# A change to a kernel

A Trainium2 kernel in Tile for eight cores. Each change is traced through the code before it is run; then its result is given, and at the end why.

## The inputs

From the reference program:

~~~python
kernel_name = 'mk_prb_d1_jaxref_r8_6e9a6e'
~~~

The reference program's inputs, by name, type and shape, before any split over the cores:

~~~text
L0_attn_x: bfloat16 [16, 256, 256]
L0_attn_wq: bfloat16 [256, 256]
L0_attn_wk: bfloat16 [256, 256]
L0_attn_wv: bfloat16 [256, 256]
L0_attn_wo: bfloat16 [256, 256]
L0_attn_fq1_w: bfloat16 [16, 16]
L0_attn_fq1_b: bfloat16 [16]
L0_attn_fq2_w: bfloat16 [16, 16]
L0_attn_fq2_b: bfloat16 [16]
L0_attn_fk1_w: bfloat16 [16, 16]
L0_attn_fk1_b: bfloat16 [16]
L0_attn_fk2_w: bfloat16 [16, 16]
L0_attn_fk2_b: bfloat16 [16]
L0_attn_norm_w: bfloat16 [16]
L0_ffn_router_w: bfloat16 [8, 256]
L0_ffn_gate_w: bfloat16 [8, 512, 256]
L0_ffn_up_w: bfloat16 [8, 512, 256]
L0_ffn_down_w: bfloat16 [8, 256, 512]
~~~

## The kernel

This version passes the check below.

~~~python
from contextlib import ExitStack
from concourse import mybir
BF = mybir.dt.bfloat16
F32 = mybir.dt.float32
ALU = mybir.AluOpType
ACTF = mybir.ActivationFunctionType
AX = mybir.AxisListType
ENG = mybir.EngineType
ALL = ("core_a", "core_b", "hbm")
GROUPS = [list(range(8))]
CAP = 128
def input_shard_spec():
    return {
        "L0_attn_x": (ALL, None, None),
        "L0_ffn_gate_w": (ALL, None, None),
        "L0_ffn_up_w": (ALL, None, None),
        "L0_ffn_down_w": (ALL, None, None),
    }
def kernel(tc, ins, outs):
    nc = tc.nc
    V, S, G, T = nc.vector, nc.scalar, nc.gpsimd, nc.tensor
    x, out = ins["L0_attn_x"], outs[0]
    with tc.sbuf_pool(name="cst", bufs=1) as cp, tc.sbuf_pool(name="rot", bufs=2) as rp, tc.psum_pool(
        name="ps", bufs=4
    ) as pp, ExitStack() as es:
        order = es.enter_context(ExitStack())
        order.enter_context(tc.manual_schedule(engines={ENG.PE, ENG.DVE, ENG.Activation, ENG.Pool, ENG.SP}))
        def mm(shape, dt=F32):
            return pp.tile(shape, dt, name="mm", tag="mm", bufs=7)
        def sb(name, shape, dt=BF):
            return cp.tile(shape, dt, name=name)
        gw = sb("gw", [128, 4, 256])
        uw = sb("uw", [128, 4, 256])
        dw = sb("dw", [128, 2, 512])
        xs = sb("xs", [128, 4, 256])
        wn = sb("wn", [128, 4, 2, 256])
        fw = sb("fw", [16, 4, 16])
        fb = sb("fb", [16, 5])
        rw = sb("rw", [8, 256])
        nc.sync.dma_start(
            out=xs[:].rearrange("p (b s) d -> p b s d", b=2), in_=x[:, :, :].rearrange("b (s p) d -> p b s d", p=128)
        )
        S.dma_start(out=uw[:], in_=ins["L0_ffn_up_w"][0].rearrange("(a p) h -> p a h", p=128))
        nc.sync.dma_start(out=gw[:], in_=ins["L0_ffn_gate_w"][0].rearrange("(a p) h -> p a h", p=128))
        nc.sync.dma_start(out=rw[:], in_=ins["L0_ffn_router_w"][:, :])
        for i, n in enumerate(["fq1", "fq2", "fk1", "fk2"]):
            nc.sync.dma_start(out=fw[:, i, :], in_=ins[f"L0_attn_{n}_w"][:, :])
        for i, n in ((2, "wv"), (1, "wk"), (0, "wq"), (3, "wo")):
            (nc.sync if i == 3 else S).dma_start(
                out=wn[:, i], in_=ins[f"L0_attn_{n}"][:, :].rearrange("(a p) d -> p a d", p=128)
            )
        ones = sb("ones", [128, 128])
        ident = sb("ident", [128, 128])
        rep = sb("rep", [16, 128])
        bd = sb("bd", [128, 128])
        bdq = sb("bdq", [128, 128])
        cmask = sb("cmask", [128, 64])
        upper = sb("upper", [128, 128])
        em4 = sb("em4", [128, 4], F32)
        emask = sb("emask", [128, 2], F32)
        lmask = sb("lmask", [128, 8, 8], F32)
        mhalf = sb("mhalf", [128, 32], F32)
        slot = sb("slot", [128, CAP])
        V.memset(ones[:], 1.0)
        V.memset(mhalf[:], -0.5)
        V.memset(em4[:], 1.0)
        V.memset(lmask[:], 1.0)
        def asel(o, i, pat, op, base, cm):
            G.affine_select(out=o, in_=i, pattern=pat, compare_op=op, fill=0.0, base=base, channel_multiplier=cm)
        asel(ident[:], ones[:], [[1, 128]], ALU.is_equal, 0, -1)
        G.dma_start(out=dw[:], in_=ins["L0_ffn_down_w"][0].rearrange("(a p) h -> p a h", p=128))
        for i, n in enumerate(["fq1_b", "fq2_b", "fk1_b", "fk2_b", "norm_w"]):
            G.dma_start(out=fb[:, i : i + 1], in_=ins[f"L0_attn_{n}"][:].unsqueeze(1))
        asel(rep[:], ones[0:16, :], [[0, 8], [1, 16]], ALU.is_equal, 0, -1)
        def late_constants():
            asel(bd[:], ones[:], [[-16, 8], [0, 16]], ALU.is_ge, 0, 1)
            asel(bd[:], bd[:], [[16, 8], [0, 16]], ALU.is_ge, 15, -1)
            asel(lmask[:], lmask[:], [[1, 8], [-1, 8]], ALU.is_gt, 0, 0)
            asel(upper[:], ones[:], [[1, 128]], ALU.is_gt, 0, -1)
            G.iota(slot[:], pattern=[[1, CAP]], base=1, channel_multiplier=0, allow_small_or_imprecise_dtypes=True)
            asel(em4[:], em4[:], [[-32, 4]], ALU.is_ge, 0, 1)
            asel(em4[:], em4[:], [[32, 4]], ALU.is_ge, 15, -1)
            for a in range(2):
                asel(cmask[a * 64 : a * 64 + 64, :], ones[a * 64 : a * 64 + 64, 0:64], [[1, 64]], ALU.is_ge, 0, -1)
        gum = sb("gum", [128, 4, 512])
        dm = sb("dm", [128, 4, 256])
        gua = sb("gua", [128, 8, 4, 512])
        da = sb("da", [128, 8, 4, 256])
        osb = sb("osb", [128, 4, 256])
        oall = [sb(f"oall{i}", [128, 8, 256]) for i in range(8)]
        most = sb("most", [16, 1], F32)
        mosts = sb("mosts", [16, 8, 1], F32)
        def busy(n):
            ps = mm([128, 128])
            for _ in range(n):
                T.matmul(ps[:], lhsT=ones[:], rhs=ones[:], start=True, stop=True)
        st = sb("st", [128, 4, 6], F32)
        mv = sb("mv", [128, 4, 2], F32)
        rs = sb("rs", [128, 4], F32)
        nm = sb("nm", [128, 4], F32)
        nr = sb("nr", [128, 4], F32)
        xn = sb("xn", [128, 4, 256])
        xT = sb("xT", [128, 2, 512])
        xnT = sb("xnT", [128, 2, 512])
        rwT = sb("rwT", [128, 2, 8])
        sw = sb("sw", [128, 8], F32)
        lg = sb("lg", [128, 4, 8], F32)
        pr = sb("pr", [128, 4, 8], F32)
        wk = sb("wk", [128, 4, 8], F32)
        wkb = sb("wkb", [128, 4, 8])
        keep = sb("keep", [128, 4, 8])
        slots = sb("slots", [128, 4, 8])
        mx = sb("mx", [128, 4], F32)
        sm = sb("sm", [128, 4], F32)
        gt = sb("gt", [128, 4, 8, 8], F32)
        eq = sb("eq", [128, 4, 8, 8], F32)
        def transposed(dst, src, eng):
            for k in range(2):
                ps = mm([128, 512], BF)
                for t in range(4):
                    T.transpose(ps[:, t * 128 : t * 128 + 128], src[:, t, k * 128 : k * 128 + 128], ident[:])
                eng[k](dst[:, k, :], ps[:])
        busy(22)
        for t in range(4):
            V.bn_stats(st[:, t, :], xs[:, t, :])
        for t in range(4):
            V.bn_aggr(mv[:, t, :], st[:, t, :])
        V.tensor_scalar_add(rs[:], mv[:, :, 1], 1e-5)
        G.tensor_tensor(out=rs[:], in0=rs[:], in1=mhalf[:, 0:4], op=ALU.pow)
        V.tensor_scalar_mul(nm[:], mv[:, :, 0], -1.0)
        transposed(xT, xs, (S.copy, V.tensor_copy))
        for w, src in enumerate((gw, uw)):
            for k in range(2):
                ps = mm([128, 512], BF)
                for a in range(4):
                    T.transpose(ps[:, a * 128 : a * 128 + 128], src[:, a, k * 128 : k * 128 + 128], ident[:])
                (V.tensor_copy if k else S.copy)(gum[:, w * 2 + k, :], ps[:])
        for c in range(2):
            ps = mm([128, 2, 256], BF)
            for a in range(2):
                for k in range(2):
                    T.transpose(
                        ps[:, a, k * 128 : k * 128 + 128],
                        dw[:, k, (2 * c + a) * 128 : (2 * c + a) * 128 + 128],
                        ident[:],
                    )
            (V.tensor_copy if c else S.copy)(dm[:, 2 * c : 2 * c + 2, :], ps[:])
        cc = es.enter_context(
            tc.collective(
                replica_groups=GROUPS, shared_outs=[gua[:], da[:], mosts[:]] + [o[:] for o in oall], sems=11
            )
        )
        def gather(dst, src, sem):
            i = cc.remote_dma_broadcast_einops(dst, src, remote_sem=sem, repeat="R p f -> S p R f")
            cc.wait_inc(sem, i, acquire=[dst])
        gather(gua[:].rearrange("p r a f -> p r (a f)"), gum[:].rearrange("p a f -> p (a f)"), cc.sems[0])
        gather(da[:].rearrange("p r a f -> p r (a f)"), dm[:].rearrange("p a f -> p (a f)"), cc.sems[1])
        ps = mm([128, 2, 8], BF)
        for k in range(2):
            T.transpose(ps[:, k, :], rw[:, k * 128 : k * 128 + 128], ident[0:8, 0:8])
        V.tensor_copy(rwT[:], ps[:])
        busy(6)
        psw = mm([128, 8])
        for k in range(2):
            T.matmul(psw[:], lhsT=ones[:], rhs=rwT[:, k], start=k == 0, stop=k == 1)
        psl = mm([128, 4, 8])
        for t in range(4):
            for k in range(2):
                T.matmul(psl[:, t], lhsT=xT[:, k, t * 128 : t * 128 + 128], rhs=rwT[:, k], start=k == 0, stop=k == 1)
        V.tensor_copy(sw[:], psw[:])
        def wide(a):
            return a.unsqueeze(2).broadcast_to([128, 4, 8])
        def center():
            for t in range(4):
                V.scalar_tensor_tensor(lg[:, t], sw[:], nm[:, t : t + 1], psl[:, t], op0=ALU.mult, op1=ALU.add)
        def choose(b):
            ts = slice(2 * b, 2 * b + 2)
            p, g, q = pr[:, ts], gt[:, ts], eq[:, ts]
            pj = p.unsqueeze(2).broadcast_to([128, 2, 8, 8])
            pe = p.unsqueeze(3).broadcast_to([128, 2, 8, 8])
            lm = lmask[:].unsqueeze(1).broadcast_to([128, 2, 8, 8])
            return [
                lambda: V.tensor_tensor(out=q, in0=pj, in1=pe, op=ALU.is_equal),
                lambda: V.tensor_tensor(out=g, in0=pj, in1=pe, op=ALU.is_gt),
                lambda: V.tensor_tensor(out=q, in0=q, in1=lm, op=ALU.mult),
                lambda: V.tensor_tensor(out=g, in0=g, in1=q, op=ALU.add),
                lambda: V.tensor_tensor(out=g, in0=g, in1=pj, op=ALU.mult),
                lambda: V.tensor_reduce(out=wk[:, ts], in_=g, axis=AX.X, op=ALU.add),
                lambda: V.tensor_single_scalar(keep[:, ts], wk[:, ts], 0.9, op=ALU.is_le),
                lambda: enlist(b),
                lambda: V.tensor_tensor(out=wkb[:, ts], in0=keep[:, ts], in1=p, op=ALU.mult),
            ]
        def enlist(b):
            ps = mm([128, 2, 8])
            for t in range(2):
                T.matmul(ps[:, t], lhsT=upper[:], rhs=keep[:, 2 * b + t], start=True, stop=t == 0)
            T.matmul(ps[:, 1], lhsT=ones[:], rhs=keep[:, 2 * b], start=False, stop=True)
            ts = slice(2 * b, 2 * b + 2)
            V.scalar_tensor_tensor(slots[:, ts], ps[:], 1.0, keep[:, ts], op0=ALU.add, op1=ALU.mult)
        chain = iter(
            [
                center,
                lambda: V.tensor_tensor(out=lg[:], in0=lg[:], in1=wide(rs[:]), op=ALU.mult),
                lambda: V.tensor_reduce(out=mx[:], in_=lg[:], axis=AX.X, op=ALU.max),
                lambda: V.tensor_tensor(out=lg[:], in0=lg[:], in1=wide(mx[:]), op=ALU.subtract),
                lambda: S.activation(pr[:], lg[:], ACTF.Exp),
                lambda: V.tensor_reduce(out=sm[:], in_=pr[:], axis=AX.X, op=ALU.add),
                lambda: V.reciprocal(sm[:], sm[:]),
                lambda: V.tensor_tensor(out=pr[:], in0=pr[:], in1=wide(sm[:]), op=ALU.mult),
                *choose(0),
                *choose(1),
            ]
        )
        def router(n):
            for _ in range(n):
                next(chain)()
        frep = sb("frep", [16, 4, 8, 16])
        fbd = sb("fbd", [128, 4, 128])
        bias = sb("bias", [128, 5], F32)
        wt = sb("wt", [128, 5, 2, 256])
        wot = sb("wot", [128, 2, 256])
        q = sb("q", [128, 2, 512])
        kk = sb("kk", [128, 2, 512])
        qeo = sb("qeo", [128, 2, 2, 512])
        kt = sb("kt", [128, 4, 256])
        def fold(i):
            wi, f = ((0, 0), (0, 1), (1, 2), (1, 3), (2, None))[i]
            ps = mm([128, 2, 256])
            for k in range(2):
                for g in range(2):
                    T.matmul(
                        ps[:, k, g * 128 : g * 128 + 128],
                        lhsT=wn[:, wi, g, k * 128 : k * 128 + 128],
                        rhs=ident[:] if f is None else fbd[:, f],
                        start=True,
                        stop=True,
                    )
            S.copy(wt[:, i], ps[:])
        def project(dst, b, g):
            pa, pb = mm([128, 512]), mm([128, 512])
            for pt, i in ((pa, b), (pb, b + 1)):
                for k in range(2):
                    T.matmul(
                        pt[:],
                        lhsT=wt[:, i, k, g * 128 : g * 128 + 128],
                        rhs=xnT[:, k, :],
                        start=k == 0,
                        stop=k == 1,
                    )
            t1 = rp.tile([128, 512], BF, name="t1")
            S.activation(t1[:], pa[:], ACTF.Identity, bias=bias[:, b : b + 1])
            V.scalar_tensor_tensor(dst[:, g], pb[:], bias[:, b + 1 : b + 2], t1[:], op0=ALU.add, op1=ALU.mult)
        def values(t):
            ps = mm([128, 16, 16])
            for k in range(2):
                T.matmul(ps[:], lhsT=xnT[:, k, t * 128 : t * 128 + 128], rhs=wt[:, 4, k], start=k == 0, stop=k == 1)
            S.copy(vb[0:64, t, :, 0, :], ps[0:64])
            S.copy(vb[64:128, t, :, 1, :], ps[64:128])
        over = sb("over", [1, 1], mybir.dt.int32)
        def longest():
            ps = mm([16, 2, 8])
            for t in range(4):
                T.matmul(ps[:, t // 2], lhsT=ones[:, 0:16], rhs=keep[:, t], start=t % 2 == 0, stop=t % 2 == 1)
            V.tensor_reduce(out=most[:], in_=ps[:], axis=AX.XY, op=ALU.max)
            gather(mosts[:], most[:], cc.sems[10])
        def overflow():
            V.tensor_reduce(out=over[:], in_=mosts[0:1], axis=AX.XY, op=ALU.max)
        hot = sb("hot", [128, 4, 8, CAP])
        spread = sb("spread", [CAP, 4, 8, 128])
        xe = sb("xe", [128, 2, 8, 2, CAP])
        ws = sb("ws", [CAP, 2, 8], F32)
        def mark(ids, t):
            V.tensor_tensor(
                out=hot[:, t],
                in0=ids[:].unsqueeze(1).broadcast_to([128, 8, CAP]),
                in1=slots[:, t].unsqueeze(2).broadcast_to([128, 8, CAP]),
                op=ALU.is_equal,
            )
        def route_x(b, e):
            ps = mm([128, 2, 2, CAP])
            for d in range(2):
                for k in range(2):
                    for t in range(2):
                        T.matmul(
                            ps[:, d, k],
                            lhsT=xn[:, 2 * b + t, k * 128 : k * 128 + 128],
                            rhs=hot[:, 2 * b + t, e + d],
                            start=t == 0,
                            stop=t == 1,
                        )
            (V.tensor_copy if e % 4 == 2 else S.copy)(xe[:, b, e : e + 2], ps[:])
        def route_w(b):
            ps = mm([CAP, 8])
            for e in range(8):
                for t in range(2):
                    T.matmul(
                        ps[:, e : e + 1],
                        lhsT=hot[:, 2 * b + t, e],
                        rhs=wkb[:, 2 * b + t, e : e + 1],
                        start=t == 0,
                        stop=t == 1,
                    )
            V.tensor_copy(ws[:, b], ps[:])
        def route_y(b):
            for t in range(2 * b, 2 * b + 2):
                ps = mm([CAP, 8, 128], BF)
                for e in range(8):
                    T.transpose(ps[:, e], hot[:, t, e], ident[:])
                (V.tensor_copy if t % 2 else S.copy)(spread[:, t], ps[:])
        oT = sb("oT", [128, 2, 512])
        kvs = sb("kvs", [128, 2, 2, 3, 128])
        sT = sb("sT", [128, 2, 4, 2, 2, 2, 64])
        def states(b):
            for g in range(2):
                ps = mm([128, 3, 8, 16])
                for j in range(3):
                    for i in range(j + 1):
                        t, a = 2 * b + i // 2, i % 2
                        T.matmul(
                            ps[:, j],
                            lhsT=kt[:, t, g * 128 : g * 128 + 128],
                            rhs=vb[:, t, g * 8 : g * 8 + 8, a, :],
                            start=i == 0,
                            stop=i == j,
                        )
                V.tensor_tensor(
                    out=kvs[:, b, g],
                    in0=ps[:].rearrange("p j h e -> p j (h e)"),
                    in1=bd[:].unsqueeze(1).broadcast_to([128, 3, 128]),
                    op=ALU.mult,
                )
        def scores(b, half):
            pss = {r: mm([128, 2, 2, 2, 64]) for r in (2 * half, 2 * half + 1)}
            for tt in range(2):
                for g in range(2):
                    for a in range(2):
                        c0 = (2 * b + tt) * 128 + a * 64
                        for r in pss:
                            T.matmul(
                                pss[r][a * 64 : a * 64 + 64, tt, g],
                                lhsT=kk[r * 32 : r * 32 + 32, g, c0 : c0 + 64],
                                rhs=qeo[r * 32 : r * 32 + 32, g, :, c0 : c0 + 64],
                                start=True,
                                stop=True,
                            )
            for r in pss:
                V.tensor_tensor(
                    out=sT[:, b, r].rearrange("p a b c f -> p (a b c) f"),
                    in0=pss[r][:].rearrange("p a b c f -> p (a b c) f"),
                    in1=cmask[:].unsqueeze(1).broadcast_to([128, 8, 64]),
                    op=ALU.mult,
                )
        def heads(b):
            po = mm([128, 2, 16, 16])
            for tt in range(2):
                rows = po[tt * 64 : tt * 64 + 64]
                t = 2 * b + tt
                first = True
                for a in range(2):
                    j = 2 * tt + a
                    if j == 0:
                        continue
                    for g in range(2):
                        c0 = t * 128 + a * 64
                        T.matmul(
                            rows[:, a, g * 8 : g * 8 + 8],
                            lhsT=q[:, g, c0 : c0 + 64],
                            rhs=kvs[:, b, g, j - 1],
                            start=first,
                            stop=False,
                            skip_group_check=True,
                        )
                        first = False
                for h in range(16):
                    p, par = h // 2, h % 2
                    T.matmul(
                        rows[:, :, h, :],
                        lhsT=sT[:, b, p % 4, tt, p // 4, par, :],
                        rhs=vb[:, t, h],
                        start=False,
                        stop=h == 15,
                        skip_group_check=True,
                    )
            sq = rp.tile([128, 32, 16], F32, name="sq")
            ob = rp.tile([128, 32, 16], F32, name="ob")
            ms = rp.tile([128, 32], F32, name="ms")
            on = rp.tile([128, 2, 256], BF, name="on")
            pv = po[:].rearrange("p a h e -> p (a h) e")
            S.activation(sq[:], pv, ACTF.Square, scale=0.25)
            S.copy(ob[:], pv)
            V.tensor_reduce(out=ms[:], in_=sq[:], axis=AX.X, op=ALU.add)
            V.tensor_scalar_add(ms[:], ms[:], 1e-5)
            G.tensor_tensor(out=ms[:], in0=ms[:], in1=mhalf[:], op=ALU.pow)
            G.tensor_tensor(
                out=on[:].rearrange("p a (h e) -> p (a h) e", e=16),
                in0=ob[:],
                in1=ms[:].unsqueeze(2).broadcast_to([128, 32, 16]),
                op=ALU.mult,
            )
            return on
        def turn(b, on):
            ps = mm([128, 2, 2, 128], BF)
            for k in range(2):
                for a in range(2):
                    T.transpose(ps[:, k, a], on[:, a, k * 128 : k * 128 + 128], ident[:])
            for k in range(2):
                dst = oT[:, k, b * 256 : b * 256 + 256].rearrange("p (t a c) -> p a t c", t=2, a=2)
                V.tensor_copy(dst, ps[:, k].rearrange("p a (t c) -> p a t c", t=2))
        def hidden(b, e):
            pg, pu = mm([128, 4, CAP]), mm([128, 4, CAP])
            for pt, o in ((pg, 0), (pu, 2)):
                for i in range(4):
                    for k in range(2):
                        T.matmul(
                            pt[:, i],
                            lhsT=gua[:, e, o + k, i * 128 : i * 128 + 128],
                            rhs=xe[:, b, e, k],
                            start=k == 0,
                            stop=k == 1,
                        )
            sg = rp.tile([128, 4, CAP], BF, name="sg")
            h = rp.tile([128, 4, CAP], BF, name="h", bufs=4)
            S.activation(sg[:], pg[:], ACTF.Silu)
            V.tensor_tensor(out=h[:], in0=pu[:], in1=sg[:], op=ALU.mult)
            return h
        def down(b, e, h):
            py = mm([CAP, 256])
            for i in range(4):
                T.matmul(py[:], lhsT=h[:, i], rhs=da[:, e, i], start=i == 0, stop=i == 3)
            y = rp.tile([CAP, 256], BF, name="y", bufs=5)
            S.activation(y[:], py[:], ACTF.Copy, scale=ws[:, b, e : e + 1])
            return y
        def scatter(b, e, y, acc):
            for t in range(2):
                T.matmul(
                    acc[:, t],
                    lhsT=spread[:, 2 * b + t, e],
                    rhs=y[:],
                    start=e == 0 and t == 0,
                    stop=e == 7,
                    skip_group_check=True,
                )
        def experts(b, after=()):
            acc = pp.tile([128, 2, 256], F32, name="acc", tag="acc", bufs=1)
            hs, ys = {}, {}
            back, lag = (2, 4) if after and b == 0 else (1, 2)
            for i in range(8 + lag):
                if i < 8:
                    hs[i] = hidden(b, i)
                if 0 <= i - back < 8:
                    ys[i - back] = down(b, i - back, hs[i - back])
                if 0 <= i - lag:
                    scatter(b, i - lag, ys[i - lag], acc)
                for at, fn in after:
                    if at == i:
                        fn(acc)
            return acc
        def silu_table():
            one = sb("one", [1, 1], F32)
            S.activation(one[:], ones[0:1, 0:1], ACTF.Silu)
        def center_x(t):
            if t == 2:
                S.activation(xn[:, t], xs[:, t], ACTF.Identity, bias=nr[:, t : t + 1], scale=rs[:, t : t + 1])
            else:
                (G if t == 3 else V).tensor_scalar(
                    xn[:, t], xs[:, t], nm[:, t : t + 1], rs[:, t : t + 1], op0=ALU.add, op1=ALU.mult
                )
        vb = sb("vb", [128, 4, 16, 2, 16])
        V.tensor_copy(frep[:], fw[:].unsqueeze(2).broadcast_to([16, 4, 8, 16]))
        router(1)
        fold(4)
        psf = mm([128, 4, 128])
        for i in range(4):
            T.matmul(psf[:, i], lhsT=frep[:, i].rearrange("p a b -> p (a b)"), rhs=rep[:], start=True, stop=True)
        busy(30)
        V.tensor_tensor(out=nr[:], in0=nm[:], in1=rs[:], op=ALU.mult)
        for t in (3, 2, 0):
            center_x(t)
        late_constants()
        G.memset(vb[:], 0.0)
        router(2)
        router(2)
        silu_table()
        center_x(1)
        V.tensor_tensor(
            out=fbd[:, 1:4], in0=psf[:, 1:4], in1=bd[:].unsqueeze(1).broadcast_to([128, 3, 128]), op=ALU.mult
        )
        router(1)
        V.tensor_scalar_mul(bdq[:], bd[:], 0.25)
        router(1)
        transposed(xnT, xn, (S.copy, V.tensor_copy))
        router(1)
        V.tensor_tensor(out=fbd[:, 0], in0=psf[:, 0], in1=bdq[:], op=ALU.mult)
        fold(2)
        fold(3)
        router(4)
        ps = mm([128, 5])
        T.matmul(ps[:], lhsT=rep[:], rhs=fb[:], start=True, stop=True)
        V.tensor_copy(bias[:], ps[:])
        router(1)
        V.tensor_scalar_mul(bias[:, 0:1], bias[:, 0:1], 0.25)
        router(2)
        project(kk, 2, 0)
        router(1)
        mark(slot, 0)
        router(1)
        mark(slot, 1)
        values(0)
        values(1)
        project(kk, 2, 1)
        values(2)
        values(3)
        fold(0)
        fold(1)
        V.tensor_reduce(out=emask[:, 0:1], in_=em4[:], axis=AX.X, op=ALU.add)
        V.tensor_scalar(emask[:, 1:2], emask[:, 0:1], -1.0, 1.0, op0=ALU.mult, op1=ALU.add)
        def queries(g):
            project(q, 0, g)
            for par in range(2):
                V.tensor_scalar_mul(qeo[:, g, par], q[:, g], emask[:, par : par + 1])
        def keys(t):
            ps = mm([128, 2, 256], BF)
            for d in range(2):
                for g in range(2):
                    c0 = (t + d) * 128
                    T.transpose(ps[:, d, g * 128 : g * 128 + 128], kk[:, g, c0 : c0 + 128], ident[:])
            (V.tensor_copy if t else S.copy)(kt[:, t : t + 2], ps[:])
        for e in range(0, 8, 2):
            route_x(0, e)
        route_w(0)
        def weights_o():
            ps = mm([128, 2, 256], BF)
            for k in range(2):
                for o in range(2):
                    T.transpose(ps[:, k, o * 128 : o * 128 + 128], wn[:, 3, o, k * 128 : k * 128 + 128], ident[:])
            S.activation(wot[:], ps[:], ACTF.Copy, scale=bias[:, 4:5])
        on = {}
        def attend(b):
            on[b] = heads(b)
        ov = out[:, :, :].rearrange("(r b) (s p) d -> p b r s d", r=8, p=128)
        def project_out(b, acc, first):
            for t in range(2):
                for k in range(2):
                    T.matmul(
                        acc[:, t],
                        lhsT=oT[:, k, (2 * b + t) * 128 : (2 * b + t) * 128 + 128],
                        rhs=wot[:, k],
                        start=first and k == 0 and t == 0,
                        stop=False,
                        skip_group_check=True,
                    )
                T.matmul(
                    acc[:, t], lhsT=ident[:], rhs=xs[:, 2 * b + t], start=False, stop=first, skip_group_check=True
                )
        part = sb("part", [128, 2, 256], F32)
        def finish_first():
            ps = mm([128, 2, 256])
            project_out(0, ps, True)
            V.tensor_tensor(out=osb[:, 0:2], in0=ps[:], in1=part[:], op=ALU.add)
            for t in range(2):
                send(t, t)
        def send(t, o):
            gather(oall[o][:], osb[:, t], cc.sems[2 + o])
            for r in range(2):
                nc.sync.dma_start(
                    out=ov[:, t // 2, 4 * r : 4 * r + 4, t % 2], in_=oall[o][:, 4 * r : 4 * r + 4]
                )
        acc = experts(
            0,
            (
                (0, lambda _: queries(0)),
                (0, lambda _: router(3)),
                (1, lambda _: queries(1)),
                (1, lambda _: keys(0)),
                (1, lambda _: router(4)),
                (2, lambda _: route_y(0)),
                (2, lambda _: router(2)),
                (2, lambda _: keys(2)),
                (3, lambda _: mark(slot, 2)),
                (3, lambda _: states(0)),
                (4, lambda _: mark(slot, 3)),
                (4, lambda _: scores(0, 0)),
                (5, lambda _: scores(0, 1)),
                (5, lambda _: route_x(1, 0)),
                (6, lambda _: attend(0)),
                (6, lambda _: states(1)),
                (7, lambda _: scores(1, 0)),
                (7, lambda _: route_x(1, 2)),
                (8, lambda _: scores(1, 1)),
                (8, lambda _: route_w(1)),
                (9, lambda _: attend(1)),
                (9, lambda _: route_x(1, 4)),
            ),
        )
        S.copy(part[:], acc[:])
        acc = experts(
            1,
            (
                (0, lambda _: route_x(1, 6)),
                (0, lambda _: weights_o()),
                (1, lambda _: route_y(1)),
                (2, lambda _: turn(0, on[0])),
                (2, lambda _: longest()),
                (3, lambda _: finish_first()),
                (4, lambda _: turn(1, on[1])),
                (5, lambda acc: project_out(1, acc, False)),
                (6, lambda _: overflow()),
            ),
        )
        V.tensor_copy(osb[:, 2], acc[:, 0])
        S.copy(osb[:, 3], acc[:, 1])
        for t in range(2, 4):
            send(t, t)
        rv = nc.values_load(over[:], min_val=0, max_val=256, skip_runtime_bounds_check_because="a list counts 256 tokens")
        order.close()
        with tc.If(rv > CAP):
            for n in range(1, 2):
                rest = sb(f"rest{n}", [128, CAP])
                V.tensor_scalar_add(rest[:], slot[:], float(n * CAP))
                for b in range(2):
                    for t in range(2):
                        mark(rest, 2 * b + t)
                    for e in range(0, 8, 2):
                        route_x(b, e)
                    route_w(b)
                    route_y(b)
                    acc = experts(b)
                    V.tensor_tensor(
                        out=osb[:, 2 * b : 2 * b + 2], in0=acc[:], in1=osb[:, 2 * b : 2 * b + 2], op=ALU.add
                    )
            for t in range(4):
                send(t, 4 + t)
~~~

## The check

Each version is built for the chip and then run in the instruction-level simulator with its race detector on. The run must end, and the outputs must be finite and agree with the reference within bounds. A version can fail by a data race, a semaphore race, a deadlock, NaN or inf, wrong values, a read of memory that it has not written, or a refusal by the build. The simulator fills memory that was never written with NaN and refuses most reads of bytes that still belong to an earlier tile. Tile gives a tile its slot at its first write; tiles of one tag take their slots in the order in which the code first writes them, while other ready work may be reordered; a deadlock over slots is found when the kernel is built. The race detector takes semaphore waits and drains, with what follows from them, as order. Queue order serves between TensorE's matmuls and transposes, except in the row-tile case below; on another engine it does not order a compute instruction's write after an earlier compute instruction's read, whatever the distance. It also counts as data races, when nothing orders them, two engines on one PSUM bank and 32-partition quadrant, reads included; two matmuls from different row tiles of one tiling mode into one bank and quadrant; and two Pool instructions in which different Q7 cores both read or both write the same 16 partitions, the cores being counted from each operand's start partition. A wait on an engine's compute instruction covers its earlier compute instructions. Most reads of SBUF or PSUM bytes last written under another tensor's name are refused, padding included.

## Change 1, to the kernel above

~~~diff
--- before.py
+++ after.py
@@ -61,6 +61,7 @@
         lmask = sb("lmask", [128, 8, 8], F32)
         mhalf = sb("mhalf", [128, 32], F32)
         slot = sb("slot", [128, CAP])
+        pslot = sb("pslot", [CAP, 1], F32)
         V.memset(ones[:], 1.0)
         V.memset(mhalf[:], -0.5)
         V.memset(em4[:], 1.0)
@@ -78,6 +79,7 @@
             asel(lmask[:], lmask[:], [[1, 8], [-1, 8]], ALU.is_gt, 0, 0)
             asel(upper[:], ones[:], [[1, 128]], ALU.is_gt, 0, -1)
             G.iota(slot[:], pattern=[[1, CAP]], base=1, channel_multiplier=0, allow_small_or_imprecise_dtypes=True)
+            G.iota(pslot[:], pattern=[[0, 1]], base=1, channel_multiplier=1, allow_small_or_imprecise_dtypes=True)
             asel(em4[:], em4[:], [[-32, 4]], ALU.is_ge, 0, 1)
             asel(em4[:], em4[:], [[32, 4]], ALU.is_ge, 15, -1)
             for a in range(2):
@@ -190,6 +192,16 @@
                 lambda: enlist(b),
                 lambda: V.tensor_tensor(out=wkb[:, ts], in0=keep[:, ts], in1=p, op=ALU.mult),
             ]
+        slotT = sb("slotT", [16, 2, 128])
+        rows = [nc.dram_tensor(f"slot_rows{b}", [16, 128], BF) for b in range(2)]
+        every = sb("every", [CAP, 2, 16, 128])
+        def tell(b):
+            ps = mm([16, 128], BF)
+            T.transpose(ps[:], slots[:, 2 * b : 2 * b + 2].rearrange("p t e -> p (t e)"), ident[:])
+            V.tensor_copy(slotT[:, b], ps[:])
+            row = rows[b]
+            nc.sync.dma_start(out=row[:, :], in_=slotT[:, b])
+            nc.sync.dma_start(out=every[:, b], in_=row[:, :].unsqueeze(0).broadcast_to([CAP, 16, 128]))
         def enlist(b):
             ps = mm([128, 2, 8])
             for t in range(2):
@@ -301,12 +313,15 @@
                         stop=t == 1,
                     )
             V.tensor_copy(ws[:, b], ps[:])
-        def route_y(b):
-            for t in range(2 * b, 2 * b + 2):
-                ps = mm([CAP, 8, 128], BF)
-                for e in range(8):
-                    T.transpose(ps[:, e], hot[:, t, e], ident[:])
-                (V.tensor_copy if t % 2 else S.copy)(spread[:, t], ps[:])
+        def route_y(b, shift=0.0):
+            V.tensor_scalar(
+                spread[:, 2 * b : 2 * b + 2].rearrange("p t e c -> p (t e) c"),
+                every[:, b],
+                pslot[:],
+                shift,
+                op0=ALU.subtract,
+                op1=ALU.is_equal,
+            )
         oT = sb("oT", [128, 2, 512])
         kvs = sb("kvs", [128, 2, 2, 3, 128])
         sT = sb("sT", [128, 2, 4, 2, 2, 2, 64])
@@ -501,6 +516,7 @@
         V.tensor_scalar_mul(bias[:, 0:1], bias[:, 0:1], 0.25)
         router(2)
         project(kk, 2, 0)
+        tell(0)
         router(1)
         mark(slot, 0)
         router(1)
@@ -573,11 +589,12 @@
                 (1, lambda _: queries(1)),
                 (1, lambda _: keys(0)),
                 (1, lambda _: router(4)),
-                (2, lambda _: route_y(0)),
                 (2, lambda _: router(2)),
+                (2, lambda _: tell(1)),
                 (2, lambda _: keys(2)),
                 (3, lambda _: mark(slot, 2)),
                 (3, lambda _: states(0)),
+                (3, lambda _: route_y(0)),
                 (4, lambda _: mark(slot, 3)),
                 (4, lambda _: scores(0, 0)),
                 (5, lambda _: scores(0, 1)),
@@ -623,7 +640,7 @@
                     for e in range(0, 8, 2):
                         route_x(b, e)
                     route_w(b)
-                    route_y(b)
+                    route_y(b, float(n * CAP))
                     acc = experts(b)
                     V.tensor_tensor(
                         out=osb[:, 2 * b : 2 * b + 2], in0=acc[:], in1=osb[:, 2 * b : 2 * b + 2], op=ALU.add
~~~

### Trace

1. The diff in order.
 - `pslot` is a new fp32 [128, 1] tile in pool `cst`.
 - `late_constants` gains `G.iota(pslot[:], pattern=[[0, 1]], base=1, channel_multiplier=1, ...)`.
 - `slotT` [16, 2, 128], two DRAM tensors `slot_rows0/1` [16, 128] and `every` [128, 2, 16, 128] are new. `tell(b)` takes one PSUM tile of tag `mm`, transposes `slots`, copies to `slotT`, stores to DRAM, and loads with a broadcast.
 - `route_y` loses 16 transposes and two `mm` tiles per call. One VectorE `tensor_scalar` over `every` and `pslot`, with a `shift`, replaces them.
 - `tell(0)` is called after `project(kk, 2, 0)`; `tell(1)` at step 2 of the first `experts`; `route_y(0)` moves from step 2 to step 3.
 - The overflow branch passes `float(n * CAP)`.

2. `pslot`. The pattern has one element, so partition p receives 1 + p, from 1 to 128. `late_constants()` runs before every `route_y` call, and the only readers are the `route_y` calls inside `experts` or later. The writer is GpSimd into SBUF under the same name. This closes.

3. Space. The growth is 32 + 512 + 8192 = 8736 bytes per partition, so a sum is worth forming, with small tiles rounded to 32 bytes.
 - Weights through `rw`: 12960. Constants through `slot`: 2368, giving 15328.
 - `gum`, `dm`, `gua`, `da`: 55296, giving 70624. `osb` and eight `oall`: 34816, giving 105440.
 - `most` through `sm`: 7136, giving 112576. `gt`, `eq`: 2048, giving 114624.
 - `frep` through `over`: 18496, giving 133120. `hot`, `spread`, `xe`, `ws`: 24640, giving 157760.
 - `oT`, `kvs`, `sT`: 13312, giving 171072. `one`, `vb`, `part`, `rest1`: 6432, giving 177504.
 - Pool `rot`: 2048 + 4096 + 4096 + 256 + 2048 + 2048 + 4096 + 2560 = 21248, giving 198752.
 With the growth the total is 207488. The Trainium skill's SBUF page gives about 208 KiB usable on trn2, or 212992 bytes. The tiles fit with about 5,300 bytes over.

4. `tell(b)` shapes. `slots[:, 2b : 2b+2]` is [128, 2, 8] bf16, viewed as [128, 16]. Its transpose is [16, 128] in a bf16 PSUM tile, an even contiguous run of 128 elements, and `V.tensor_copy` moves it to SBUF bf16. The store writes 16 rows of 128. The load repeats the source through a zero step; the destination `every[:, b]` names each element once. Row t*8 + e, column c then holds the slot of token c for expert e, the same on every partition. The shapes close. No PSUM operand reaches a DMA or GpSimd.

5. Who writes `slots` before `tell(0)` reads it? The sole writer is `enlist(b)`: `V.scalar_tensor_tensor(slots[:, ts], ps[:], 1.0, keep[:, ts], ...)`. It runs as an element of `chain`, so the chain must be counted.
 - Indices 0 to 7: `center`, multiply by `rs`, max, subtract, Exp, sum, reciprocal, multiply by `sm`.
 - `choose(0)` is 8 to 16: is_equal 8, is_gt 9, mult 10, add 11, mult 12, reduce 13, `keep` 14, `enlist(0)` 15, `wkb` 16.
 - `choose(1)` is 17 to 25, with `keep` at 23, `enlist(1)` at 24 and `wkb` at 25.

6. The `router` calls, in program order.
 - `router(1)` before `fold(4)`: 0.
 - `router(2)`, `router(2)` after `G.memset(vb[:], 0.0)`: 1, 2, then 3, 4.
 - `router(1)` after the `fbd[:, 1:4]` product: 5. `router(1)` after `bdq`: 6. `router(1)` after `transposed(xnT, ...)`: 7.
 - `router(4)` after `fold(3)`: 8 to 11. `router(1)` after the `bias` copy: 12.
 - `router(2)` after `bias[:, 0:1]` is scaled: 13, 14. The last of these writes `keep[:, 0:2]`.
 - Then `project(kk, 2, 0)`, then the added `tell(0)`.
 - Then `router(1)`: 15, which is `enlist(0)`. Then `mark(slot, 0)`, `router(1)`: 16, and `mark(slot, 1)`.
 A cross-check: 17 elements are consumed before `experts`, and `router(3)`, `router(4)`, `router(2)` take 9 more, 26 in all, the chain's length. The placement of `mark(slot, 0)`, which needs `slots`, right after index 15 agrees.

7. Hence `tell(0)` is written one router call before the `enlist(0)` that first writes `slots`. Could reordering repair this? `manual_schedule(engines={ENG.PE, ENG.DVE, ...})` names PE and DVE, and a dependency tracked from access history makes a later write wait on an earlier read; it does not move the read after the write. Could an earlier write supply the bytes? `slots = sb("slots", [128, 4, 8])` is the tile's only creation, with no memset, and `enlist(1)` writes columns 2 and 3 later still. So `T.transpose(ps[:], slots[:, 0:2]...)` takes bytes never written under that name, on every schedule. The read does not depend on data.

8. What follows from that read? The simulator holds NaN there, or the read is refused for want of a written tile. If the run went on, the NaN would pass through the PSUM copy, both DMAs and `every[:, 0]`. The `is_equal` in `route_y(0)` would yield a mask without valid matches, so batch 0's expert outputs would be lost. The unwritten read comes before any such value reaches an output.

9. `tell(1)`: at loop step 2, `router(2)` runs 24 and 25, then `tell(1)`. `enlist(1)` has written `slots[:, 2:4]` before the read. This call is placed correctly, which shows by contrast the slip in `tell(0)`.

10. DRAM round trip. `row` is written by one sync DMA and read by the next on the same queue. The Trainium skill's DMA page states that two DMAs through one queue are not ordered and that the completion semaphore must be awaited. Whether the tracker follows a raw `nc.dram_tensor` is not shown by the printed lines; this stays possible, not established, and comes after the transpose in any case.

11. `route_y` arithmetic. `every - pslot == shift`: with shift 0, slot p + 1 matches partition p; an unkept token has 0, and 0 - (p + 1) is never 0. With shift 128, slot p + 129 matches, as does `rest = slot + 128` in `mark`. Slots up to 256 are exact in bf16. The operands are SBUF with one [128, 1] scalar and one immediate, legal on VectorE. `spread[:, 2b : 2b+2]` is first read by `scatter(0, 0, ...)` at step 4 because `lag` is 4, and `route_y(0)` is at step 3. This closes.

12. Tag `mm`. `tell` adds a tile that is written and drained at once; `route_y` drops two per call. Seven slots rotate with a short-lived extra user, so no cycle forms from these lines.

13. Weighing. The certain fault is `tell(0)` reading `slots[:, 0:2]` before chain index 15 writes it, on all schedules and before the DRAM round trip and `route_y`. The DRAM ordering is only possible and later. The forecast is a read of unwritten memory; a lesser chance is that it is reported as NaN instead.

Verdict before the run: it reads memory that it has not written, or goes out of bounds (chance of passing: 3 in 100).

### Result

The version produced NaN or inf.

~~~text
concourse.bass_interp.WorkerFailure: Worker process crashed during simulation: 1 (exit code 1), 2 (exit code 1), 3 (exit code 1), 4 (exit code 1), 5 (exit code 1), 7 (exit code 1)
Worker 1 raised bass_rust.NonfiniteError: mm_437 has 2048 nan elements, 100%
(The other workers' errors are in this exception's `raised`, and on stderr.)
~~~

## Trying a fix

Step 7 found this fault. The [16, 128] tile in `tell` has 2048 elements, the count that worker 1 reports for `mm_437`, all NaN. `tell(0)` must follow the `router(1)` that runs `enlist(0)`, chain index 15; step 9 shows that `tell(1)` already follows its writer.

~~~diff
--- before.py
+++ after.py
@@ -517,6 +517,6 @@
         router(2)
         project(kk, 2, 0)
+        router(1)
         tell(0)
-        router(1)
         mark(slot, 0)
         router(1)
~~~

Index 15 writes `slots[:, 0:2]` in all 128 partitions before the transpose reads it, so `mm_437` becomes finite. Tiles and space stay the same; the `mm` tile of `enlist(0)` is now taken before that of `tell(0)`, and both drain at once. The main remaining risk is the store and load through `slot_rows0`, which the NaN hid: the load must wait for the store's completion. `route_y(0)` still precedes the first scatter. Chance of passing: 87 in 100.

The patched version passed the check.

The run confirms that, with `enlist(0)` ahead of `tell(0)`, no NaN or other failure is left in the simulator; the patched version was not run on a chip. The patch cures the fault: the transpose now reads written slots. It gives up no part of the change, and only puts the new reader one `router` call later. `tell(1)` needed no mending. The pass also covers the round trip through `slot_rows0`, but only in the simulator.

## Why change 1 failed

The rule that applies here comes from the check: memory that was never written holds NaN, and in this kernel the transpose carried it into the PSUM tile `mm_437`. Dependency tracking does not help a reader written before the first writer, because it makes the later write wait for the read. Before the change, the first reader of `slots` was `mark(slot, 0)`, which stands after the `router(1)` that runs `enlist(0)`.

On a chip this does harm, by the code though not run there: `tell(0)` would copy leftover SBUF bytes into `every[:, 0]`, `route_y(0)` would compare those, and batch 0's tokens would receive wrong expert rows. The checker is not merely objecting.

The trace in hindsight. The trace found the right cause, but the run reported NaN in a PSUM tile, not the refused read that was forecast. Steps 5 to 7 decided it, and they hold: the chain count puts `tell(0)` between indices 14 and 15.

Step 13's "a lesser chance is that it is reported as NaN instead" ranked the reports the wrong way round for this case: the check fills unwritten memory with NaN, and worker 1 reports `mm_437` as all NaN. Step 8's "or the read is refused for want of a written tile" is not what the run reported here.

The space sum of 207488 bytes recounts. The DRAM round trip that step 10 doubts is in the patched version too, unchanged, and the simulator and its race detector accepted it; the printed lines do not show the wait between the store and the load.

To carry over. When a change adds a reader of a tile whose writer runs from a shared iterator such as `chain`, count the entries consumed before the new call and confirm that the writing entry comes first. If neither the tile nor an earlier tile wrote those bytes, expect NaN or a refused read in the simulator.
